# A change to a kernel

A Trainium2 kernel in raw Bass. Each change is traced through the code before it is run; then its result is given, and at the end why.

## The inputs

From the reference program:

~~~python
kernel_name = 'mk_prb_d1_jaxref_r4_321df6'
_drawn_inputs = setup_inputs
def setup_inputs(seed: int=0):
    np.random.seed(seed)
    _w = jnp.asarray
    def _L0_attn_setup():
        import jax, jax.numpy as jnp
        import numpy as np
        NUM_HEADS = 16
        ROPE_BASE = 10000.0
        def _rotate_half(x):
            half = x.shape[-1] // 2
            x1, x2 = (x[..., :half], x[..., half:])
            return jnp.concatenate((-x2, x1), axis=-1)
        def _rope_cos_sin(seq_len, dim, dtype):
            inv_freq = 1.0 / ROPE_BASE ** (jnp.arange(0, dim, 2, dtype=jnp.float32) / dim)
            t = jnp.arange(seq_len, dtype=jnp.float32)
            freqs = jnp.einsum('i,j->ij', t, inv_freq)
            emb = jnp.concatenate((freqs, freqs), axis=-1)
            return (emb.astype(dtype), None)
        key = jax.random.key(seed)
        k1, k2, k3 = jax.random.split(key, 3)
        B, S, D = (4, 256, 512)
        return {'hidden_states': jax.random.normal(k1, (B, S, D), dtype=jnp.float32), 'w_qkv': jax.random.normal(k2, (3 * D, D), dtype=jnp.float32) * 0.02, 'b_qkv': jax.random.normal(k3, (3 * D,), dtype=jnp.float32) * 0.02}
    _L0_attn_in = _L0_attn_setup()
    def _L0_ffn_setup():
        import jax, jax.numpy as jnp
        import numpy as np
        GROUP_SIZE = 64
        def ternary_quant(w_fp32, g=GROUP_SIZE):
            w = w_fp32.astype(jnp.bfloat16)
            w_g = w.reshape(-1, g)
            scale = jnp.clip(jnp.mean(jnp.abs(w_g), axis=-1, keepdims=True), 1e-08, None)
            q = jnp.clip(jnp.round(w_g / scale), -1, 1)
            w_hat = (q * scale).reshape(w.shape)
            return w + jax.lax.stop_gradient(w_hat - w)
        def rms_norm(x):
            eps = jnp.finfo(x.dtype).eps.astype(jnp.float32)
            xf = x.astype(jnp.float32)
            inv = jax.lax.rsqrt(jnp.mean(xf * xf, axis=-1, keepdims=True) + eps)
            return (xf * inv).astype(x.dtype)
        key = jax.random.key(seed)
        k1, k2, k3 = jax.random.split(key, 3)
        B, S, D = (2, 512, 512)
        H = 4 * D
        x = jax.random.normal(k1, (B, S, D), dtype=jnp.float32).astype(jnp.bfloat16)
        w_gate_up = jax.random.normal(k2, (2 * H, D), dtype=jnp.float32) * 0.02
        w_proj = jax.random.normal(k3, (D, H), dtype=jnp.float32) * 0.02
        return {'x': x, 'w_gate_up': w_gate_up, 'w_proj': w_proj}
    _L0_ffn_in = _L0_ffn_setup()
    _d = {'L0_attn_hidden_states': _L0_attn_in['hidden_states'], 'L0_attn_w_qkv': _L0_attn_in['w_qkv'], 'L0_attn_b_qkv': _L0_attn_in['b_qkv'], 'L0_ffn_w_gate_up': _L0_ffn_in['w_gate_up'], 'L0_ffn_w_proj': _L0_ffn_in['w_proj']}
    _x0 = _d['L0_attn_hidden_states']
    _d['L0_attn_hidden_states'] = jax.random.normal(jax.random.fold_in(jax.random.key(seed), 1), (1, 4096, 512), dtype=_x0.dtype)
    del _x0
    return _d
def setup_inputs(seed=0):
    import zlib
    import numpy as np
    out = dict(_drawn_inputs(seed))
    spreads = {}
    factors = {'L0_attn_w_qkv': 2.983, 'L0_attn_b_qkv': 3.284}
    for name, (base, spread) in spreads.items():
        noise = np.random.default_rng([zlib.crc32(name.encode()), seed]).standard_normal(out[name].shape)
        drawn = base * np.exp(spread * noise) if base else spread * noise
        out[name] = jnp.asarray(drawn.astype(out[name].dtype))
    for name, factor in factors.items():
        out[name] = (out[name] * factor).astype(out[name].dtype)
    return out
~~~

## The kernel

This version passes the check below. Parts that the changes do not touch are left out, as marked.

~~~python
from contextlib import ExitStack
import numpy as np
import concourse.bass as bass
from concourse import mybir
ALU = mybir.AluOpType
ACT = mybir.ActivationFunctionType
AX = mybir.AxisListType
F32 = mybir.dt.float32
F32R = mybir.dt.float32r
BF16 = mybir.dt.bfloat16
P = 128
T = 4096
D = 512
HEADS = 16
HD = D // HEADS
HID = 4 * D
G = 512
NG = T // G
TPG = G // P
NT = T // P
KT = D // P
HT = HID // P
QKT = 2 * D // P
QUANT = 2 * HID * KT * P // P + HT * D
QC = QUANT // G
QPG = QC // NG
QGROUP = 64
GU_COLS = 2 * HT * KT * P
DMA = 16
MASKED = -1.0e30
SCALE = 1.0 / float(np.sqrt(np.float32(HD)))
LN_EPS = 1e-5
RMS_EPS = float(np.finfo(np.float32).eps)
ROT = [(i + HD // 2) % HD for i in range(HD)]
def declare(nc):
    dram = lambda name, shape, dt: nc.dram_tensor(name, shape, dt, kind="Internal").ap()
# ... lines 37 to 41 left out
        y=dram("y_heads", [HEADS, P, NT, HD], F32),
    )
class Own:
    def __init__(self, eng, sem, start=0):
        self.eng, self.sem, self.start, self.n = eng, sem, start, 0
    def step(self, ins):
        self.n += 1
        ins.then_inc(self.sem, 1)
        self.eng.wait_ge(self.sem, self.start + self.n)
def constants(nc, ctx, K):
    sb = lambda name, shape, dt: ctx.enter_context(nc.sbuf_tensor(name, shape, dt))
    K["ident"] = sb("ident", [P, P], F32)
    K["identb"] = sb("identb", [P, P], BF16)
    K["mask_q"] = sb("mask_q", [P, P], BF16)
    K["mask_k"] = sb("mask_k", [P, P], BF16)
    K["block1"] = sb("block1", [P, P], BF16)
    K["fold"] = sb("fold", [P, HD], F32)
    K["ones"] = sb("ones", [P, 1], F32)
    K["ones_hd"] = sb("ones_hd", [P, HD], F32)
    K["pick"] = sb("pick", [P, 1], F32)
    K["zeros"] = sb("zeros", [P, G], BF16)
    K["const_step"] = ctx.enter_context(nc.semaphore("const_step"))
    K["const_ready"] = ctx.enter_context(nc.semaphore("const_ready"))
    with nc.Block() as block:
        @block.gpsimd
        def _(pool):
            own = Own(pool, K["const_step"])
            own.step(pool.memset(K["ident"][:, :], 0.0))
            own.step(pool.memset(K["identb"][:, :], 0.0))
            own.step(pool.memset(K["mask_q"][:, :], 0.0))
            own.step(pool.memset(K["mask_k"][:, :], 0.0))
            own.step(pool.memset(K["fold"][:, :], 0.0))
            own.step(pool.memset(K["block1"][:, :], 0.0))
            own.step(pool.memset(K["block1"][0:QGROUP, 0:QGROUP], 1.0))
            own.step(pool.memset(K["block1"][QGROUP:P, QGROUP:P], 1.0))
            own.step(pool.memset(K["ones"][:, :], 1.0))
            own.step(pool.memset(K["ones_hd"][:, :], 1.0))
            own.step(pool.memset(K["pick"][:, :], 0.0))
            for a in range(P // HD):
                own.step(pool.memset(K["pick"][a * HD:a * HD + 1, :], 1.0))
            own.step(pool.memset(K["zeros"][:, :], 0.0))
            for m in (K["ident"], K["identb"]):
                own.step(pool.affine_select(out=m[:, :], in_=m[:, :], compare_op=ALU.not_equal, fill=1.0,
                                            base=0, pattern=[[-1, P]], channel_multiplier=1))
            own.step(pool.affine_select(out=K["mask_q"][:, :], in_=K["mask_q"][:, :], compare_op=ALU.is_ge,
                                        fill=MASKED, base=0, pattern=[[-1, P]], channel_multiplier=1))
            own.step(pool.affine_select(out=K["mask_k"][:, :], in_=K["mask_k"][:, :], compare_op=ALU.is_ge,
                                        fill=MASKED, base=0, pattern=[[1, P]], channel_multiplier=-1))
            for a in range(P // HD):
                own.step(pool.affine_select(out=K["fold"][:, :], in_=K["fold"][:, :],
                                            compare_op=ALU.not_equal, fill=1.0, base=-HD * a,
                                            pattern=[[-1, HD]], channel_multiplier=1))
def project(nc, K, S, x, w_qkv, b_qk, b_v, rope, w_mlp):
    ctx = ExitStack()
    with ctx:
        sb = lambda name, shape, dt: ctx.enter_context(nc.sbuf_tensor(name, shape, dt))
        ps = lambda name, shape, dt: ctx.enter_context(nc.psum_tensor(name, shape, dt))
        sem = lambda name: ctx.enter_context(nc.semaphore(name))
# ... lines 100 to 164 left out
        dve_step = sem("dve_step")
# ... lines 166 to 168 left out
        WQ_CHUNKS = KT * 3 * D // cols
# ... lines 170 to 244 left out
        def ternary(dve, own, g, k):
# ... lines 246 to 251 left out
            own.step(dve.tensor_tensor(wh[:, :], wks[:, :], wg[j][:, :], ALU.mult))
            dve.tensor_tensor(wd[j][:, :], wh[:, :], wb[j][:, :], ALU.subtract).then_inc(wd_ready, 1)
        NORM_STEPS = 2 + 5
        GROUP_STEPS = NORM_STEPS + 4 * QPG
        @block.vector
        def _(dve):
            dve.sem_inc(xlo_ready, 2)
            dve.sem_inc(er_ready, 2)
            dve.sem_inc(elo_ready, 2)
            own = Own(dve, dve_step)
            dve.wait_ge(x_loaded[0], DMA)
            norm_stats(dve, own, 0)
            dve.wait_ge(sd_ready, 1)
            norm_apply(dve, own, 0)
            for c in range(WQ_CHUNKS):
                dve.wait_ge(wqkv_hi, c + 1)
                sl = slice(c * cols, (c + 1) * cols)
                dve.tensor_tensor(w_lo_flat[:, sl], wq[c][:, :], w_hi_flat[:, sl].bitcast(F32),
                                  ALU.subtract).then_inc(wqkv_split, 1)
            dve.wait_ge(bias_loaded, 2 * DMA)
            with dve.Fori(0, NG // 2) as i:
                own = Own(dve, dve_step, i * (2 * GROUP_STEPS) + NORM_STEPS)
                for b in range(2):
                    g = 2 * i + b
                    for t in range(TPG):
                        dve.wait_ge(xhi_ready, TPG * g + t + 1)
                        dve.tensor_tensor(x_lo[b][:, :, t * P:(t + 1) * P], tr[t % 2][:, :, :],
                                          x_hi[b][:, :, t * P:(t + 1) * P].bitcast(F32),
                                          ALU.subtract).then_inc(xlo_ready, 1)
                        if t >= 1:
                            v_bias(dve, g, t - 1)
                    v_bias(dve, g, TPG - 1)
                    for e in range(QKT + 2):
                        if e < QKT:
                            dve.wait_ge(e32_ready, QKT * (g + 1) + e + 1)
                            dve.sem_inc(gate, 1)
                            dve.stream_shuffle(rot[e % 2][:, :], e32[e % 2][:, :], ROT).then_inc(rot_ready, 1)
                        if 1 <= e <= QKT:
                            dve.wait_ge(rope_parts, QKT * g + e + 2)
                            dve.wait_ge(elo_ready, QKT * g + e)
                            dve.tensor_tensor(er[(e - 1) % 2][:, :], ec[(e - 1) % 2][:, :], es[(e - 1) % 2][:, :],
                                              ALU.add).then_inc(er_ready, 1)
                        if e >= 2:
                            dve.wait_ge(ehi_ready, QKT * g + e - 1)
                            dve.tensor_tensor(e_lo[e % 2][:, :], er[e % 2][:, :], e_hi[e % 2][:, :].bitcast(F32),
                                              ALU.subtract).then_inc(elo_ready, 1)
                        if 1 <= e <= QPG:
                            ternary(dve, own, g, e - 1)
                        if e == 4:
                            dve.wait_ge(x_loaded[1 - b], DMA * (i + 1 + b))
                            norm_stats(dve, own, 1 - b)
                        if e == 6:
                            dve.wait_ge(sd_ready, g + 2)
                            norm_apply(dve, own, 1 - b)
                assert own.n == 2 * GROUP_STEPS
        @block.scalar
        def _(act):
# ... lines 309 to 318 left out
            with act.Fori(0, NG // 2) as i:
                for b in range(2):
# ... lines 321 to 326 left out
                    for e in range(QKT + 1):
# ... lines 328 to 350 left out
                        if e >= 3:
# ... lines 352 to 355 left out
                            act.activation(wqo[:, k * G:(k + 1) * G], wo[k % 3][:, :],
                                           ACT.Copy).then_inc(wqo_ready, 1)
                        if e == 5:
                            act.wait_ge(var_ready, g + 2)
                            act.activation(sd[:, :], ve[:, :], ACT.Sqrt).then_inc(sd_ready, 1)
        @block.gpsimd
        def _(pool):
            pool.sem_inc(rope_parts, 2)
            pool.sem_inc(wo_ready, 3)
            with pool.Fori(0, NG // 2) as i:
                for b in range(2):
                    g = 2 * i + b
                    for e in range(QKT):
                        if e == 0:
                            pool.wait_ge(cs_loaded[b], (i + 1) * DMA)
                        pool.wait_ge(e32_ready, QKT * (g + 1) + e + 1)
                        pool.wait_ge(er_ready, QKT * g + e + 1)
                        pool.tensor_tensor(ec[e % 2][:, :], e32[e % 2][:, :], cs[b][:, 0, :], ALU.mult)
                        pool.wait_ge(rot_ready, QKT * g + e + 1)
                        pool.tensor_tensor(es[e % 2][:, :], rot[e % 2][:, :], cs[b][:, 1, :],
                                           ALU.mult).then_inc(rope_parts, 1)
                        if e >= 2:
                            k = e - 2
                            pool.wait_ge(wd_ready, QPG * g + k + 1)
                            pool.wait_ge(wqo_ready, QPG * g + k + 1)
                            pool.tensor_tensor(wo[k % 3][:, :], wb[k % 3][:, :], wd[k % 3][:, :],
                                               ALU.add).then_inc(wo_ready, 1)
        @block.tensor
        def _(pe):
# ... lines 385 to 407 left out
            with pe.Fori(0, NG // 2) as i:
                for b in range(2):
# ... lines 410 to 418 left out
                    for e in range(QKT):
# ... lines 420 to 429 left out
                        if e < QPG:
                            pe.wait_ge(wa_ready, QPG * g + e + 2)
                            pe.wait_ge(wm_ready, QPG * g + e + 1)
                            pe.matmul(qs[e % 2][:, :], K["block1"][:, :], wa[e % 3][:, :], start=True,
                                      stop=True).then_inc(qsum_ready, 1)
def mlp(nc, K, S, x):
    ctx = ExitStack()
    with ctx:
        sb = lambda name, shape, dt: ctx.enter_context(nc.sbuf_tensor(name, shape, dt))
        ps = lambda name, shape, dt: ctx.enter_context(nc.psum_tensor(name, shape, dt))
        sem = lambda name: ctx.enter_context(nc.semaphore(name))
# ... lines 441 to 471 left out
        dve_step = sem("m_dve_step")
# ... lines 473 to 476 left out
        def _(sp):
            for s in y_stored:
                sp.sem_inc(s, DMA)
            sp.dma_start(x_hi[:, :, :].bitcast(F32), S["xn"][0, 0]).then_inc(xn_loaded, DMA)
            sp.dma_start(x_lo[:, :, :].bitcast(F32), S["xn"][0, 1]).then_inc(xn_loaded, DMA)
            for c in range(NG):
                sp.dma_start(wt[:, c * cols:(c + 1) * cols].bitcast(F32), S["wt"][c]).then_inc(wt_loaded[c], DMA)
            with sp.Fori(0, NG) as g:
                sp.wait_ge(y_ready, TPG * g + 2)
                sp.dma_start(xr[:, :, :], x[g]).then_inc(xr_loaded, DMA)
                sp.wait_ge(gu_ready, 2 * HT * (g + 1))
                nxt = (g + 1) % NG
                sp.dma_start(x_hi[:, :, :].bitcast(F32), S["xn"][nxt, 0]).then_inc(xn_loaded, DMA)
                sp.dma_start(x_lo[:, :, :].bitcast(F32), S["xn"][nxt, 1]).then_inc(xn_loaded, DMA)
                for t in range(TPG):
                    sp.wait_ge(y_ready, TPG * g + t + 3)
                    sp.dma_start(S["y"][:, :, TPG * g + t, :].rearrange("h p d -> p h d"),
                                 yt[t % 2][:, :].rearrange("p (h d) -> p h d", d=HD)).then_inc(y_stored[t % 2], DMA)
            for b in range(2):
                sp.wait_ge(y_stored[b], (1 + NT // 2) * DMA)
            sp.wait_ge(xn_loaded, 2 * (NG + 1) * DMA)
        @block.tensor
        def _(pe):
            pe.sem_inc(ss_ready, 1)
            def group(g, first):
                for j in range(HT):
                    for u in range(2):
                        at = (2 * j + u) * KT * P
                        if j == 0 and u == 0:
                            pe.wait_ge(xn_loaded, 2 * DMA * (g + 1))
                        if first and at % cols < KT * P:
                            pe.wait_ge(wt_loaded[(at + KT * P - 1) // cols], DMA)
                        pe.wait_ge(hf_ready, HT * g + j + 1)
                        out = gu[2 * (j % 2) + u][:, :]
                        for k in range(KT):
                            w = wt[:, at + k * P:at + (k + 1) * P]
                            pe.matmul(out, w, x_hi[:, k, :], start=(k == 0), stop=False)
                            last = pe.matmul(out, w, x_lo[:, k, :], start=False, stop=(k == KT - 1))
                        last.then_inc(gu_ready, 1)
                for t in range(TPG):
                    tok = slice(t * P, (t + 1) * P)
                    pe.wait_ge(y_ready, TPG * g + t + 1)
                    for j in range(HT):
                        at = GU_COLS + j * D
                        if first and t == 0 and (j == 0 or at % cols < D):
                            pe.wait_ge(wt_loaded[at // cols], DMA)
                        if t == 0:
                            pe.wait_ge(hl_ready, HT * g + j + 3)
                        w = wt[:, at:at + D]
                        pe.matmul(pr[t % 2][:, :], h_hi[:, j, tok], w, start=(j == 0), stop=False)
                        last = pe.matmul(pr[t % 2][:, :], h_lo[:, j, tok], w, start=False, stop=(j == HT - 1))
                    last.then_inc(pr_ready, 1)
                    if t == 0:
                        pe.wait_ge(sqa_step, HT * (g + 1) + 2)
                        for s in range(TPG):
                            last = pe.matmul(pss[:, s:s + 1], sqa[:, s * P:(s + 1) * P], K["ones"][:, :],
                                             start=True, stop=True)
                        last.then_inc(ss_ready, 1)
            group(0, True)
            with pe.Fori(1, NG) as g:
                group(g, False)
        @block.scalar
        def _(act):
            act.sem_inc(sq_ready, 2)
            with act.Fori(0, NG) as g:
                for j in range(HT + 1):
                    if j < HT:
                        act.wait_ge(gu_ready, 2 * (HT * g + j) + 1)
                        act.wait_ge(hf_ready, HT * g + j + 1)
                        act.activation(sg[j % 2][:, :], gu[2 * (j % 2)][:, :], ACT.Silu).then_inc(silu_ready, 1)
                    if j >= 1:
                        act.wait_ge(hf_ready, HT * g + j + 2)
                        act.activation(h_hi[:, j - 1, :], hf[(j - 1) % 2][:, :], ACT.Copy).then_inc(hh_ready, 1)
                        act.wait_ge(sqa_step, HT * g + j)
                        act.activation(sq[(j - 1) % 2][:, :], hf[(j - 1) % 2][:, :],
                                       ACT.Square).then_inc(sq_ready, 1)
                act.wait_ge(ms_ready, g + 1)
                act.activation(sd[:, :], ms[:, :], ACT.Sqrt).then_inc(msd_ready, 1)
        @block.gpsimd
        def _(pool):
            pool.sem_inc(sqa_step, 2)
            with pool.Fori(0, NG) as g:
                for j in range(HT):
                    pool.wait_ge(sq_ready, HT * g + j + 3)
                    if j == 0:
                        pool.wait_ge(ss_ready, g + 1)
                        pool.sem_inc(gate, 1)
                        pool.tensor_copy(sqa[:, :], sq[0][:, :]).then_inc(sqa_step, 1)
                    else:
                        pool.wait_ge(sqa_step, HT * g + j + 2)
                        pool.tensor_tensor(sqa[:, :], sqa[:, :], sq[j % 2][:, :], ALU.add).then_inc(sqa_step, 1)
        DVE_STEPS = 5
        @block.vector
        def _(dve):
            dve.sem_inc(hf_ready, 2)
            dve.sem_inc(hl_ready, 2)
            dve.sem_inc(y_ready, 2)
            with dve.Fori(0, NG) as g:
                own = Own(dve, dve_step, DVE_STEPS * g)
                for j in range(HT + 1):
                    if j < HT:
                        dve.wait_ge(silu_ready, HT * g + j + 1)
                        dve.wait_ge(gu_ready, 2 * (HT * g + j) + 2)
                        dve.wait_ge(sq_ready, HT * g + j + 1)
                        dve.wait_ge(hl_ready, HT * g + j + 1)
                        dve.tensor_tensor(hf[j % 2][:, :], sg[j % 2][:, :], gu[2 * (j % 2) + 1][:, :],
                                          ALU.mult).then_inc(hf_ready, 1)
                    if j >= 1:
                        dve.wait_ge(hh_ready, HT * g + j)
                        dve.tensor_tensor(h_lo[:, j - 1, :], hf[(j - 1) % 2][:, :], h_hi[:, j - 1, :].bitcast(F32),
                                          ALU.subtract).then_inc(hl_ready, 1)
                dve.wait_ge(ss_ready, g + 2)
                dve.tensor_scalar(ms[:, :], pss[:, :], 1.0 / HID, RMS_EPS, ALU.mult, ALU.add).then_inc(ms_ready, 1)
                dve.wait_ge(msd_ready, g + 1)
                own.step(dve.reciprocal(r1[:, :], sd[:, :]))
                own.step(dve.tensor_tensor(r2[:, :], r1[:, :], ms[:, :], ALU.mult))
                own.step(dve.scalar_tensor_tensor(out=r3[:, :], in0=r2[:, :], scalar=1.0, in1=sd[:, :],
                                                  op0=ALU.mult, op1=ALU.add))
                own.step(dve.tensor_scalar(r1[:, :], r3[:, :], 0.5, None, ALU.mult))
                own.step(dve.reciprocal(inv[:, :], r1[:, :]))
                dve.wait_ge(xr_loaded, DMA * (g + 1))
                for t in range(TPG):
                    dve.wait_ge(pr_ready, TPG * g + t + 1)
                    dve.wait_ge(y_stored[t % 2], (TPG // 2 * g + t // 2 + 1) * DMA)
                    dve.scalar_tensor_tensor(out=yt[t % 2][:, :], in0=pr[t % 2][:, :], scalar=inv[:, t:t + 1],
                                             in1=xr[:, t, :], op0=ALU.mult, op1=ALU.add).then_inc(y_ready, 1)
def attend(nc, K, S, out):
    QUADS = NG * (NG + 1) // 2
    MAXES = TPG * QUADS
    PER_QUAD = MAXES // QUADS
    LEAD = 12
    AHEAD = LEAD * PER_QUAD
    RING = 6
    BANKS = 3
    BY_PE = {0: (0,), 3: (2,), 4: (2,), 5: (2, 4), 6: (2, 4), 7: (2, 4, 7)}
    COPY_AT = 2
    FOLD_LAG = 2
    ROWS = 3 * HD
    LOADS = 7 * DMA
    LAST_HEAD_GROUPS = 4
    quads = [(g, q) for g in range(NG) for q in range(g + 1)]
    chunks = [(g, t, c) for g in range(NG) for t in range(TPG) for c in range(g + 1)]
    ends = {chunks.index((g, TPG - 1, g)): g for g in range(NG)}
    assert sum(at < AHEAD for at in ends) == LAST_HEAD_GROUPS and 2 * QUADS % RING == 0
    assert 2 * QUADS * TPG % BANKS == 0
# ... lines 622 to 624 left out
    def pool_quads(n):
        both = by_pool + by_pool
        return sum(both[:n]) if n >= 0 else -sum(both[n:])
    def nth(groups, i, b, g):
        return len(groups) * (2 * i + b) + groups.index(g)
    def maxima(n):
        for p in range(AHEAD + PER_QUAD * n, AHEAD + PER_QUAD * (n + 1)):
            yield p, p // MAXES, p % MAXES
    def ended(n):
        found = [(h, ends[c]) for _, h, c in maxima(n) if c in ends]
        assert len(found) <= 1
        return found[0] if found else None
    def closing(n):
        if not 0 <= n < 2 * QUADS:
            return None
        g, q = quads[n % QUADS]
        return (n // QUADS, g) if q == g else None
    def folded(n):
        return closing(n - FOLD_LAG)
    rows_at = {}
    for n in range(2 * QUADS):
        if ended(n):
            at = n + 1
            while folded(at) or at in rows_at:
                at += 1
            rows_at[at] = ended(n)
    assert max(rows_at) < 2 * QUADS
    ctx = ExitStack()
    with ctx:
        sb = lambda name, shape, dt: ctx.enter_context(nc.sbuf_tensor(name, shape, dt))
        ps = lambda name, shape, dt: ctx.enter_context(nc.psum_tensor(name, shape, dt))
        sem = lambda name: ctx.enter_context(nc.semaphore(name))
        kst = [sb(f"kst{b}", [P, T], F32R) for b in range(2)]
        qst = [sb(f"qst{b}", [P, T], F32R) for b in range(2)]
        vh = [sb(f"vh{b}", [P, NT, HD], F32) for b in range(2)]
        yh = [sb(f"yh{b}", [P, NT, HD], F32) for b in range(2)]
        pt = [sb(f"p{b}", [P, TPG, G], F32) for b in range(RING)]
        pmax = sb("pmax", [P, TPG, NG], F32)
        gmax = sb("gmax", [P, TPG], F32)
        nm = [sb(f"nm{b}", [P, TPG, 2], F32) for b in range(2)]
        acc = [sb(f"acc{b}", [P, 2, G], F32) for b in range(2)]
        accs = [sb(f"accs{b}", [P, G], F32) for b in range(2)]
        ot = [sb(f"ot{b}", [P, G], F32) for b in range(2)]
        lt = [sb(f"lt{b}", [P, G], F32) for b in range(2)]
        rec = sb("rec", [P, TPG], F32)
        on = sb("on", [P, TPG, HD], F32)
        st = [ps(f"st{b}", [P, G], F32) for b in range(BANKS)]
        mx = [ps(f"mx{b}", [P, G], F32) for b in range(2)]
        pv = ps("pv", [P, G], F32)
        sums = ps("sums", [P, G], F32)
        misc = ps("misc", [P, G], F32)
        fold = misc[:, 0:TPG * (HD + 1)].rearrange("p (t d) -> p t d", d=HD + 1)
        ones_set = sem("ones_set")
# ... lines 678 to 680 left out
        mx_ready, mx_read = sem("mx_ready"), sem("mx_read")
        nm_ready, nmt_ready, qrow_ready = sem("nm_ready"), sem("nmt_ready"), sem("qrow_ready")
        st_ready, p_ready = sem("st_ready"), sem("p_ready")
        pv_done = sem("pv_done")
# ... lines 685 to 692 left out
        dve_step, pool_step = sem("a_dve_step"), sem("a_pool_step")
        block = ctx.enter_context(nc.Block())
        def width(quad, j):
            g, q = quad
            return slice(j * P if q == g else 0, G)
        @block.sync
        def _(sp):
            def load_qkv(b, h):
                for rows, part in ((0, 0), (1, 0), (2, 1)):
                    sp.dma_start(qst[b][rows * HD:(rows + 1) * HD, :].bitcast(F32), S["qk"][0, part, h]).then_inc(qkv_loaded[b], DMA)
                for rows, part in ((0, 0), (1, 1), (2, 0)):
                    sp.dma_start(kst[b][rows * HD:(rows + 1) * HD, :].bitcast(F32), S["qk"][1, part, h]).then_inc(qkv_loaded[b], DMA)
                sp.dma_start(vh[b][:, :, :], S["v"][h]).then_inc(qkv_loaded[b], DMA)
            sp.sem_inc(out_stored[1], DMA)
            load_qkv(0, 0)
            sp.dma_start(yh[0][:, :, :], S["y"][0]).then_inc(y_loaded[0], DMA)
            out_v = out.rearrange("(t p) (h d) -> h p t d", p=P, d=HD)
            with sp.Fori(0, HEADS // 2) as i:
                sp.wait_ge(pv_done, 2 * QUADS * i + RING)
                load_qkv(1, 2 * i + 1)
                sp.wait_ge(out_stored[1], (i + 1) * DMA)
                sp.dma_start(yh[1][:, :, :], S["y"][2 * i + 1]).then_inc(y_loaded[1], DMA)
                sp.wait_ge(pv_done, 2 * QUADS * i + QUADS + RING)
                nxt = (2 * i + 2) % HEADS
                load_qkv(0, nxt)
                sp.wait_ge(out_ready, 2 * i + 1)
                sp.dma_start(out_v[2 * i], yh[0][:, :, :]).then_inc(out_stored[0], DMA)
                sp.wait_ge(out_stored[0], (i + 1) * DMA)
                sp.dma_start(yh[0][:, :, :], S["y"][nxt]).then_inc(y_loaded[0], DMA)
                sp.wait_ge(out_ready, 2 * i + 2)
                sp.dma_start(out_v[2 * i + 1], yh[1][:, :, :]).then_inc(out_stored[1], DMA)
            sp.wait_ge(out_stored[0], HEADS // 2 * DMA)
            sp.wait_ge(out_stored[1], (HEADS // 2 + 1) * DMA)
            sp.wait_ge(y_loaded[0], (HEADS // 2 + 1) * DMA)
        @block.tensor
        def _(pe):
            pe.sem_inc(pv_done, RING)
            pe.sem_inc(fold_done, 2)
            def max_chunk(k, b, c):
                g, t, kc = chunks[c]
                q = slice(g * G + t * P, g * G + (t + 1) * P)
                w = (t + 1) * P if kc == g else G
                if not isinstance(k, int) or k >= 2:
                    pe.wait_ge(mx_read, k - 1)
                diag = kc == g
                last = pe.matmul(mx[c % 2][:, 0:w], qst[b][0:ROWS, q], kst[b][0:ROWS, kc * G:kc * G + w],
                                 start=True, stop=not diag)
                if diag:
                    last = pe.matmul(mx[c % 2][:, w - P:w], K["identb"][:, :], K["mask_q"][:, :],
                                     start=False, stop=True)
                last.then_inc(mx_ready, 1)
            def turn_maxima(gg, g):
                pe.wait_ge(nm_ready, gg + 1)
                for t in range(TPG):
                    last = pe.transpose(misc[0:2, t * P:(t + 1) * P], nm[g % 2][:, t, :], K["ident"][:, :])
                last.then_inc(nmt_ready, 1)
            def scores(m, r, b, quad, j, gg):
                g, q = quad
                if j == 0 and q == 0:
                    pe.wait_ge(qrow_ready, gg + 1)
                if not isinstance(m, int) or m >= BANKS:
                    pe.wait_ge(p_ready, m - BANKS + 1)
                kb, w, diag, bank = TPG * q + j, width(quad, j), q == g, st[r % BANKS]
                last = pe.matmul(bank[:, w], kst[b][0:ROWS + 2, kb * P:(kb + 1) * P],
                                 qst[b][0:ROWS + 2, g * G + w.start:(g + 1) * G], start=True, stop=not diag)
                if diag:
                    last = pe.matmul(bank[:, w.start:w.start + P], K["identb"][:, :], K["mask_k"][:, :],
                                     start=False, stop=True)
                last.then_inc(st_ready, 1)
            def per_quadrant(bank, r, quad, weights, first):
                g, q = quad
                if first and g == 0:
                    pe.matmul(bank[:, :], K["zeros"][:, 0:P], K["zeros"][:, :], start=True, stop=False,
                              skip_group_check=True)
                for j in range(TPG):
                    w = width(quad, j)
                    last = pe.matmul(bank[j * HD:(j + 1) * HD, w], weights(j), pt[r % RING][:, j, w],
                                     start=(first and g > 0), stop=(q == g), skip_group_check=True)
                return last
            def values(i, n, r, b, quad, gg):
                g, q = quad
                pe.wait_ge(p_ready, TPG * (n + 1))
                if q in BY_PE.get(g, ()):
                    if q == BY_PE[g][0]:
                        pe.wait_ge(sums_copied, nth(summed_groups, i, b, g) + 1)
                    last = per_quadrant(sums, r, quad, lambda j: K["ones_hd"][:, :], q == BY_PE[g][0])
                    if q == BY_PE[g][-1]:
                        last.then_inc(sums_done, 1)
                if q == 0:
                    pe.wait_ge(o_copied, gg + 1)
                last = per_quadrant(pv, r, quad, lambda j: vh[b][:, TPG * q + j, :], q == 0)
                last.then_inc(pv_done, 1)
            def fold_tile(i, b, gg, g, t):
                sources = []
                if t == 0:
                    pe.wait_ge(o_copied, gg + 2)
                if g in pooled_groups:
                    if t == 0:
                        pe.wait_ge(acc_ready, nth(pooled_groups, i, b, g) + 2)
                    sources.append((accs[g % 2], K["ones"][:, :]))
                if g in summed_groups:
                    if t == 0:
                        pe.wait_ge(sums_copied, nth(summed_groups, i, b, g) + 2)
                    sources.append((lt[g % 2], K["pick"][:, :]))
                tok = slice(t * P, (t + 1) * P)
                pe.matmul(fold[:, t, 0:HD], ot[g % 2][:, tok], K["fold"][:, :], start=True, stop=True)
                for a, (src, ones) in enumerate(sources):
                    last = pe.matmul(fold[:, t, HD:HD + 1], src[:, tok], ones, start=(a == 0),
                                     stop=(a == len(sources) - 1))
                if t == TPG - 1:
                    last.then_inc(fold_done, 1)
            pe.wait_ge(ones_set, 2)
            pe.wait_ge(qkv_loaded[0], LOADS)
            waiting = []
            for c in range(AHEAD):
                max_chunk(c, 0, c)
                if c in ends:
                    waiting.append((c + PER_QUAD, ends[c]))
                if waiting and (c == waiting[0][0] or c == AHEAD - 1):
                    g = waiting.pop(0)[1]
                    if g >= 1:
                        pe.wait_ge(qrow_ready, g)
                    turn_maxima(g, g)
            assert not waiting
            for j in range(TPG):
                scores(j, j, 0, (0, 0), j, 0)
            with pe.Fori(0, HEADS // 2) as i:
                group0, quad0 = 2 * NG * i, 2 * QUADS * i
                last_misc = None
                def misc_free():
                    if last_misc is None:
                        pe.wait_ge(qrow_ready, group0 + LAST_HEAD_GROUPS)
                        pe.wait_ge(fold_read, group0 + 1)
                    elif last_misc[0] == "rows":
                        pe.wait_ge(qrow_ready, last_misc[1] + 1)
                    else:
                        pe.wait_ge(fold_read, last_misc[1] + 2)
                for n in range(2 * QUADS):
# ... lines 831 to 843 left out
                        if folded(n):
                            h, g = folded(n)
                            if j == 0:
                                misc_free()
                                last_misc = ("fold", group0 + h * NG + g)
                            fold_tile(i, h, last_misc[1], g, j)
                    values(i, quad0 + n, n, b, quad, gg)
                misc_free()
                last_misc = ("fold", group0 + 2 * NG - 1)
                for t in range(TPG):
                    fold_tile(i, 1, last_misc[1], NG - 1, t)
        @block.scalar
        def _(act):
            act.sem_inc(o_copied, 1)
            act.sem_inc(sums_copied, 1)
            def rows(gg, b, g):
                act.wait_ge(nmt_ready, gg + 1)
                act.activation(qst[b][ROWS:ROWS + 2, g * G:(g + 1) * G], misc[0:2, :], ACT.Copy).then_inc(qrow_ready, 1)
            def exps(i, n, r, quad, blocks):
                for j in blocks:
                    act.wait_ge(st_ready, TPG * n + j + 1)
                    if j == 0 and i is not None:
                        act.wait_ge(pv_done, n + 1)
                        act.wait_ge(sum_done, RING + 2 * sum(by_pool) * i + pool_quads(r - RING + 1))
                    w = width(quad, j)
                    act.activation(pt[r % RING][:, j, w], st[(TPG * r + j) % BANKS][:, w], ACT.Exp,
                                   scale=SCALE).then_inc(p_ready, 1)
            def copies(i, n):
                b, (g, q) = n // QUADS, quads[n % QUADS]
                gg = 2 * NG * i + b * NG + g
                if g in BY_PE and q == BY_PE[g][-1]:
                    act.wait_ge(sums_done, nth(summed_groups, i, b, g) + 1)
                    act.wait_ge(fold_done, gg + 1)
                    act.activation(lt[g % 2][:, :], sums[:, :], ACT.Copy).then_inc(sums_copied, 1)
                if q == g:
                    act.wait_ge(pv_done, 2 * QUADS * i + n + 1 + RING)
                    act.wait_ge(fold_done, gg + 1)
                    act.activation(ot[g % 2][:, :], pv[:, :], ACT.Copy).then_inc(o_copied, 1)
            for g in range(LAST_HEAD_GROUPS):
                rows(g, 0, g)
            exps(None, 0, 0, quads[0], range(TPG))
            with act.Fori(0, HEADS // 2) as i:
                group0, quad0 = 2 * NG * i, 2 * QUADS * i
                for n in range(2 * QUADS):
                    quad = quads[(n + 1) % QUADS]
                    exps(i, quad0 + n + 1, n + 1, quad, range(0, COPY_AT))
                    if n >= 1:
                        copies(i, n - 1)
                    exps(i, quad0 + n + 1, n + 1, quad, range(COPY_AT, TPG))
                    if n in rows_at:
                        h, g = rows_at[n]
                        rows(group0 + h * NG + g, h % 2, g)
                copies(i, 2 * QUADS - 1)
        @block.vector
        def _(dve):
            dve.sem_inc(fold_read, 1)
            def max_chunk(k, c):
                g, t, kc = chunks[c]
                w = (t + 1) * P if kc == g else G
                dve.wait_ge(mx_ready, k + 1)
                dve.reduce_max(pmax[:, t, kc:kc + 1], mx[c % 2][:, 0:w], axis=AX.X).then_inc(mx_read, 1)
            def negate(own, k, gg, g):
                dve.wait_ge(mx_read, k)
                own.step(dve.tensor_reduce(gmax[:, :], pmax[:, :, 0:g + 1], axis=AX.X, op=ALU.max, negate=True))
                if not isinstance(gg, int) or gg >= 2:
                    dve.wait_ge(nmt_ready, gg - 1)
                own.step(dve.tensor_copy(nm[g % 2][:, :, 0].bitcast(F32R), gmax[:, :]))
                dve.tensor_tensor(nm[g % 2][:, :, 1], gmax[:, :], nm[g % 2][:, :, 0],
                                  ALU.subtract).then_inc(nm_ready, 1)
            own = Own(dve, dve_step)
            for c in range(AHEAD):
                max_chunk(c, c)
                if c in ends:
                    negate(own, c + 1, ends[c], ends[c])
            first = own.n
            with dve.Fori(0, HEADS // 2) as i:
                group0 = 2 * NG * i
                own = Own(dve, dve_step, i * (2 * (2 * NG) * 2) + first)
                for n in range(2 * QUADS):
                    for p, h, c in maxima(n):
                        max_chunk(2 * MAXES * i + p, c)
                        if c in ends:
                            negate(own, 2 * MAXES * i + p + 1, group0 + h * NG + ends[c], ends[c])
                    done = [folded(n)] if folded(n) else []
                    if n == 2 * QUADS - 1:
                        done.append((1, NG - 1))
                    for b, g in done:
                        gg = group0 + b * NG + g
                        dve.wait_ge(fold_done, gg + 3)
                        own.step(dve.reciprocal(rec[:, :], fold[:, :, HD]))
                        own.step(dve.tensor_tensor(on[:, :, :], fold[:, :, 0:HD],
                                                   rec[:, :].unsqueeze(2).to_broadcast([P, TPG, HD]), ALU.mult))
                        if g == 0:
                            dve.wait_ge(y_loaded[b], DMA * (i + 1))
                        y = yh[b][:, TPG * g:TPG * (g + 1), :]
                        last = dve.tensor_tensor(y, y, on[:, :, :], ALU.add)
                        last.then_inc(fold_read, 1)
                        if g == NG - 1:
                            dve.wait_ge(fold_read, gg + 2)
                            dve.sem_inc(out_ready, 1)
                assert own.n == 2 * (2 * NG) * 2
        @block.gpsimd
        def _(pool):
            for b in range(2):
                pool.memset(kst[b][ROWS:ROWS + 2, :].bitcast(F32), 1.0).then_inc(ones_set, 1)
            pool.wait_ge(ones_set, 2)
            pool.sem_inc(sum_done, RING)
            pool.sem_inc(acc_ready, 1)
            def add(own, out, a, b):
                own.step(pool.tensor_tensor(out, a, b, ALU.add))
            def adds(quad):
                g, q = quad
                return 4 if q == g else 1 if q == 0 else 2
            steps = 2 * sum(adds(quad) for quad, p in zip(quads, by_pool) if p)
            with pool.Fori(0, HEADS // 2) as i:
                group0, quad0 = 2 * NG * i, 2 * QUADS * i
                own = Own(pool, pool_step, steps * i)
                for n in range(2 * QUADS):
                    b, (g, q) = n // QUADS, quads[n % QUADS]
                    gg = group0 + b * NG + g
                    e, a = pt[n % RING], acc[g % 2]
                    if by_pool[n % QUADS]:
                        if q == g:
                            for j in range(TPG):
                                pool.wait_ge(p_ready, TPG * (quad0 + n) + j + 1)
                                w = width((g, q), j)
                                add(own, a[:, j % 2, w], a[:, j % 2, w], e[:, j, w])
                        elif q == 0:
                            pool.wait_ge(p_ready, TPG * (quad0 + n) + 4)
                            pool.wait_ge(acc_ready, nth(pooled_groups, i, b, g) + 1)
                            add(own, a[:, :, :], e[:, 0:2, :], e[:, 2:4, :])
                        else:
                            pool.wait_ge(p_ready, TPG * (quad0 + n) + 2)
                            add(own, a[:, :, :], a[:, :, :], e[:, 0:2, :])
                            pool.wait_ge(p_ready, TPG * (quad0 + n) + 4)
                            add(own, a[:, :, :], a[:, :, :], e[:, 2:4, :])
                        pool.sem_inc(sum_done, 1)
                    if q == g and g in pooled_groups:
                        pool.wait_ge(fold_done, gg + 1)
                        pool.tensor_tensor(accs[g % 2][:, :], a[:, 0, :], a[:, 1, :], ALU.add).then_inc(acc_ready, 1)
                assert own.n == steps
def _rope_tables():
# ... lines 986 to 990 left out
    rows = np.tile(both, (1, 1, P // HD))
    return np.ascontiguousarray(rows.reshape(2, NG, G, P).transpose(1, 3, 0, 2)).astype(np.float32)
def build(nc, x, w_qkv, b_qk, b_v, w_mlp, rope, out):
    S = declare(nc)
    K = {}
# ... lines 996 to 1002 left out
def kernel(L0_attn_hidden_states, L0_attn_w_qkv, L0_attn_b_qkv, L0_ffn_w_gate_up, L0_ffn_w_proj):
# ... lines 1004 to 1016 left out
    args = [nc.dram_tensor(n, a.shape, mybir.dt.from_np(a.dtype), kind="ExternalInput").ap() for n, a in arrays.items()]
    out = nc.dram_tensor("out", (T, D), F32, kind="ExternalOutput").ap()
# ... lines 1019 to 1022 left out
~~~

## The check

Each version is built for the chip and then run in the instruction-level simulator with its race detector on. The run must end, and the outputs must be finite and agree with the reference within bounds. A version can fail by a data race, a semaphore race, a deadlock, NaN or inf, wrong values, a read of memory that it has not written, or a refusal by the build. The simulator fills memory that was never written with NaN and refuses most reads of bytes that still belong to an earlier tile.

## Change 1, to the kernel above

~~~diff
--- before.py
+++ after.py
@@ -45,8 +45,12 @@
     def __init__(self, eng, sem, start=0):
         self.eng, self.sem, self.start, self.n = eng, sem, start, 0
     def step(self, ins):
+        self.later(ins)
+        self.wait()
+    def later(self, ins):
         self.n += 1
         ins.then_inc(self.sem, 1)
+    def wait(self):
         self.eng.wait_ge(self.sem, self.start + self.n)
 def constants(nc, ctx, K):
     sb = lambda name, shape, dt: ctx.enter_context(nc.sbuf_tensor(name, shape, dt))
@@ -610,8 +614,10 @@
     BANKS = 3
     BY_PE = {0: (0,), 3: (2,), 4: (2,), 5: (2, 4), 6: (2, 4), 7: (2, 4, 7)}
     COPY_AT = 2
+    NEGATE_STEPS = 5
     FOLD_LAG = 2
     ROWS = 3 * HD
+    MROWS = 3
     LOADS = 7 * DMA
     LAST_HEAD_GROUPS = 4
     quads = [(g, q) for g in range(NG) for q in range(g + 1)]
@@ -644,7 +650,7 @@
     rows_at = {}
     for n in range(2 * QUADS):
         if ended(n):
-            at = n + 1
+            at = n + 2
             while folded(at) or at in rows_at:
                 at += 1
             rows_at[at] = ended(n)
@@ -659,9 +665,10 @@
         vh = [sb(f"vh{b}", [P, NT, HD], F32) for b in range(2)]
         yh = [sb(f"yh{b}", [P, NT, HD], F32) for b in range(2)]
         pt = [sb(f"p{b}", [P, TPG, G], F32) for b in range(RING)]
-        pmax = sb("pmax", [P, TPG, NG], F32)
+        pmax = [sb(f"pmax{b}", [P, TPG, NG], F32) for b in range(2)]
         gmax = sb("gmax", [P, TPG], F32)
-        nm = [sb(f"nm{b}", [P, TPG, 2], F32) for b in range(2)]
+        rest = sb("rest", [P, TPG], F32)
+        nm = [sb(f"nm{b}", [P, TPG, MROWS], BF16) for b in range(2)]
         acc = [sb(f"acc{b}", [P, 2, G], F32) for b in range(2)]
         accs = [sb(f"accs{b}", [P, G], F32) for b in range(2)]
         ot = [sb(f"ot{b}", [P, G], F32) for b in range(2)]
@@ -744,7 +751,8 @@
             def turn_maxima(gg, g):
                 pe.wait_ge(nm_ready, gg + 1)
                 for t in range(TPG):
-                    last = pe.transpose(misc[0:2, t * P:(t + 1) * P], nm[g % 2][:, t, :], K["ident"][:, :])
+                    last = pe.matmul(misc[0:MROWS, t * P:(t + 1) * P], nm[g % 2][:, t, :], K["identb"][:, :],
+                                     start=True, stop=True)
                 last.then_inc(nmt_ready, 1)
             def scores(m, r, b, quad, j, gg):
                 g, q = quad
@@ -753,35 +761,38 @@
                 if not isinstance(m, int) or m >= BANKS:
                     pe.wait_ge(p_ready, m - BANKS + 1)
                 kb, w, diag, bank = TPG * q + j, width(quad, j), q == g, st[r % BANKS]
-                last = pe.matmul(bank[:, w], kst[b][0:ROWS + 2, kb * P:(kb + 1) * P],
-                                 qst[b][0:ROWS + 2, g * G + w.start:(g + 1) * G], start=True, stop=not diag)
+                last = pe.matmul(bank[:, w], kst[b][0:ROWS + MROWS, kb * P:(kb + 1) * P],
+                                 qst[b][0:ROWS + MROWS, g * G + w.start:(g + 1) * G], start=True, stop=not diag)
                 if diag:
                     last = pe.matmul(bank[:, w.start:w.start + P], K["identb"][:, :], K["mask_k"][:, :],
                                      start=False, stop=True)
                 last.then_inc(st_ready, 1)
-            def per_quadrant(bank, r, quad, weights, first):
+            def per_quadrant(bank, r, quad, weights, first, half):
                 g, q = quad
-                if first and g == 0:
+                if first and g == 0 and half == 0:
                     pe.matmul(bank[:, :], K["zeros"][:, 0:P], K["zeros"][:, :], start=True, stop=False,
                               skip_group_check=True)
                 for j in range(TPG):
-                    w = width(quad, j)
-                    last = pe.matmul(bank[j * HD:(j + 1) * HD, w], weights(j), pt[r % RING][:, j, w],
-                                     start=(first and g > 0), stop=(q == g), skip_group_check=True)
+                    w = slice(max(width(quad, j).start, half * G // 2), (half + 1) * G // 2)
+                    if w.start < w.stop:
+                        last = pe.matmul(bank[j * HD:(j + 1) * HD, w], weights(j), pt[r % RING][:, j, w],
+                                         start=(first and g > 0 and half == 0), stop=(q == g), skip_group_check=True)
                 return last
-            def values(i, n, r, b, quad, gg):
+            def values(i, n, r, b, quad, gg, half):
                 g, q = quad
-                pe.wait_ge(p_ready, TPG * (n + 1))
+                if half == 0:
+                    pe.wait_ge(p_ready, TPG * (n + 1))
                 if q in BY_PE.get(g, ()):
-                    if q == BY_PE[g][0]:
+                    if q == BY_PE[g][0] and half == 0:
                         pe.wait_ge(sums_copied, nth(summed_groups, i, b, g) + 1)
-                    last = per_quadrant(sums, r, quad, lambda j: K["ones_hd"][:, :], q == BY_PE[g][0])
-                    if q == BY_PE[g][-1]:
+                    last = per_quadrant(sums, r, quad, lambda j: K["ones_hd"][:, :], q == BY_PE[g][0], half)
+                    if q == BY_PE[g][-1] and half == 1:
                         last.then_inc(sums_done, 1)
-                if q == 0:
+                if q == 0 and half == 0:
                     pe.wait_ge(o_copied, gg + 1)
-                last = per_quadrant(pv, r, quad, lambda j: vh[b][:, TPG * q + j, :], q == 0)
-                last.then_inc(pv_done, 1)
+                last = per_quadrant(pv, r, quad, lambda j: vh[b][:, TPG * q + j, :], q == 0, half)
+                if half == 1:
+                    last.then_inc(pv_done, 1)
             def fold_tile(i, b, gg, g, t):
                 sources = []
                 if t == 0:
@@ -807,7 +818,7 @@
             for c in range(AHEAD):
                 max_chunk(c, 0, c)
                 if c in ends:
-                    waiting.append((c + PER_QUAD, ends[c]))
+                    waiting.append((c + NEGATE_STEPS + 2, ends[c]))
                 if waiting and (c == waiting[0][0] or c == AHEAD - 1):
                     g = waiting.pop(0)[1]
                     if g >= 1:
@@ -847,7 +858,8 @@
                                 misc_free()
                                 last_misc = ("fold", group0 + h * NG + g)
                             fold_tile(i, h, last_misc[1], g, j)
-                    values(i, quad0 + n, n, b, quad, gg)
+                        if j % 2 == 1:
+                            values(i, quad0 + n, n, b, quad, gg, j // 2)
                 misc_free()
                 last_misc = ("fold", group0 + 2 * NG - 1)
                 for t in range(TPG):
@@ -858,7 +870,7 @@
             act.sem_inc(sums_copied, 1)
             def rows(gg, b, g):
                 act.wait_ge(nmt_ready, gg + 1)
-                act.activation(qst[b][ROWS:ROWS + 2, g * G:(g + 1) * G], misc[0:2, :], ACT.Copy).then_inc(qrow_ready, 1)
+                act.activation(qst[b][ROWS:ROWS + MROWS, g * G:(g + 1) * G], misc[0:MROWS, :], ACT.Copy).then_inc(qrow_ready, 1)
             def exps(i, n, r, quad, blocks):
                 for j in blocks:
                     act.wait_ge(st_ready, TPG * n + j + 1)
@@ -901,29 +913,47 @@
                 g, t, kc = chunks[c]
                 w = (t + 1) * P if kc == g else G
                 dve.wait_ge(mx_ready, k + 1)
-                dve.reduce_max(pmax[:, t, kc:kc + 1], mx[c % 2][:, 0:w], axis=AX.X).then_inc(mx_read, 1)
-            def negate(own, k, gg, g):
-                dve.wait_ge(mx_read, k)
-                own.step(dve.tensor_reduce(gmax[:, :], pmax[:, :, 0:g + 1], axis=AX.X, op=ALU.max, negate=True))
-                if not isinstance(gg, int) or gg >= 2:
-                    dve.wait_ge(nmt_ready, gg - 1)
-                own.step(dve.tensor_copy(nm[g % 2][:, :, 0].bitcast(F32R), gmax[:, :]))
-                dve.tensor_tensor(nm[g % 2][:, :, 1], gmax[:, :], nm[g % 2][:, :, 0],
-                                  ALU.subtract).then_inc(nm_ready, 1)
+                dve.reduce_max(pmax[g % 2][:, t, kc:kc + 1], mx[c % 2][:, 0:w], axis=AX.X).then_inc(mx_read, 1)
+            def negate(own, step, k, gg, g):
+                if not isinstance(k, int) or own.n:
+                    own.wait()
+                parts = nm[g % 2]
+                if step == 0:
+                    dve.wait_ge(mx_read, k)
+                    own.later(dve.tensor_reduce(gmax[:, :], pmax[g % 2][:, :, 0:g + 1], axis=AX.X, op=ALU.max, negate=True))
+                elif step == 1:
+                    if not isinstance(gg, int) or gg >= 2:
+                        dve.wait_ge(nmt_ready, gg - 1)
+                    own.later(dve.tensor_copy(parts[:, :, 0], gmax[:, :]))
+                elif step == 2:
+                    own.later(dve.tensor_tensor(rest[:, :], gmax[:, :], parts[:, :, 0], ALU.subtract))
+                elif step == 3:
+                    own.later(dve.tensor_copy(parts[:, :, 1], rest[:, :]))
+                elif step == 4:
+                    own.later(dve.tensor_tensor(parts[:, :, 2], rest[:, :], parts[:, :, 1], ALU.subtract))
+                    own.wait()
+                    dve.sem_inc(nm_ready, 1)
+            def negations(p):
+                for step in reversed(range(NEGATE_STEPS)):
+                    e = p - 1 - step
+                    if e >= 0 and e % MAXES in ends:
+                        yield step, e // MAXES, ends[e % MAXES], e
             own = Own(dve, dve_step)
             for c in range(AHEAD):
                 max_chunk(c, c)
-                if c in ends:
-                    negate(own, c + 1, ends[c], ends[c])
+                for step, _, g, e in negations(c):
+                    negate(own, step, e + 1, g, g)
             first = own.n
+            assert first == LAST_HEAD_GROUPS * NEGATE_STEPS
             with dve.Fori(0, HEADS // 2) as i:
                 group0 = 2 * NG * i
-                own = Own(dve, dve_step, i * (2 * (2 * NG) * 2) + first)
+                steps = 2 * NG * (NEGATE_STEPS + 2)
+                own = Own(dve, dve_step, i * steps + first)
                 for n in range(2 * QUADS):
                     for p, h, c in maxima(n):
                         max_chunk(2 * MAXES * i + p, c)
-                        if c in ends:
-                            negate(own, 2 * MAXES * i + p + 1, group0 + h * NG + ends[c], ends[c])
+                        for step, eh, g, e in negations(p):
+                            negate(own, step, 2 * MAXES * i + e + 1, group0 + eh * NG + g, g)
                     done = [folded(n)] if folded(n) else []
                     if n == 2 * QUADS - 1:
                         done.append((1, NG - 1))
@@ -941,11 +971,11 @@
                         if g == NG - 1:
                             dve.wait_ge(fold_read, gg + 2)
                             dve.sem_inc(out_ready, 1)
-                assert own.n == 2 * (2 * NG) * 2
+                assert own.n == steps
         @block.gpsimd
         def _(pool):
             for b in range(2):
-                pool.memset(kst[b][ROWS:ROWS + 2, :].bitcast(F32), 1.0).then_inc(ones_set, 1)
+                pool.memset(kst[b][ROWS:ROWS + MROWS, :].bitcast(F32), 1.0).then_inc(ones_set, 1)
             pool.wait_ge(ones_set, 2)
             pool.sem_inc(sum_done, RING)
             pool.sem_inc(acc_ready, 1)
~~~

### Trace

**Step 1: the hunks in order.**
- `Own` splits `step` into `later` (count, increment) and `wait`.
- Constants: `NEGATE_STEPS = 5`, `MROWS = 3`.
- `rows_at` starts at `n + 2` instead of `n + 1`.
- `pmax` becomes two buffers, `rest` is new, `nm` becomes `[P, TPG, 3]` BF16.
- `turn_maxima`: a bf16 matmul by `identb` into `misc[0:3]`.
- `scores` contracts over 99 rows instead of 98.
- `per_quadrant` and `values` take `half`, 256 columns of `pv`/`sums` each.
- The PE prologue turns at `c + 7`; in the loop `values` runs at j = 1 and j = 3.
- ACT `rows` copies three rows.
- DVE `negate` is cut into five steps, scheduled by `negations`; step totals change.
- Pool memsets three rows of `kst`.

**Step 2: do `Own` totals agree?** QUADS = 36, MAXES = 144, PER_QUAD = 4, AHEAD = 48. The ends are 3, 11, 23, 39, 59, 83, 111, 143. Step s of end e runs at p = e + 1 + s. In the prologue, end 39 uses p = 40..44, below 48, so 4 × 5 = 20 and the assert holds. The loop runs p = 48..335; its ends are 59, 83, 111, 143, 147, 155, 167, 183, 203, 227, 255, 287, 291, 299, 311, 327, sixteen of them, the last finishing at 332. The first trip looks back only to e = 43, so 39 is not repeated. 80 + 2 × 16 folds = 112 = 16 × 7. The counts match `assert own.n == steps`.

**Step 3: can a DVE step read unfinished data?** Every `negate` begins with `own.wait()` except when `own.n` is 0 in the prologue, where nothing precedes. In the loop, n = 0 gives the start value, already reached. So gmax → parts 0 → rest → parts 1 → parts 2 are each separated by a wait. The tight place is e = 143 and e = 147: at p = 148 step 4 of group 7 and step 0 of group 0 meet. `reversed(range(NEGATE_STEPS))` gives step 4 first, and `gmax` was last read by step 2 at p = 146. `rest` is rewritten at p = 150, after step 4's own wait. No overlap.

**Step 4: is `pmax` overwritten early?** Step 0 at p = e + 1 follows `max_chunk(e + 1)`, which writes the other parity. Reuse of a parity is closest after group 7: its read is at p = 144, and group 1 writes `pmax[1]` at p = 148, with the wait at step 1 (p = 145) between. `dve.wait_ge(mx_read, k)` with k = e + 1 covers all chunks up to e. An extra increment from chunk e + 1 comes later on the same strict FIFO queue, so it cannot stand in for an earlier one.

**Step 5: `nm` and its consumer.** Step 1 waits `nmt_ready` ≥ gg − 1, meaning the turn of gg − 2. For e = 155 it runs in iteration 27, and gg − 2 (e = 143) is turned at 25. For e = 59 of a later trip, the predecessor e = 311 was turned at 67. `nm_ready` is raised by `dve.sem_inc(nm_ready, 1)` after `own.wait()`, so all three parts have landed. The matmul takes lhsT [128, 3] and rhs [128, 128], both bf16, giving fp32 [3, 128] in one bank, `start=True, stop=True`. Sole contribution, so values are exact. The three bf16 parts preserve the maximum closely; row 98 of `kst` is 1.0 by the memset before `ones_set`, and row 98 of `qst` is written by `rows` before `qrow_ready`. Start partition 96 with three rows stays inside one quadrant. Extra space is some hundred bytes.

**Step 6: prologue deadlock?** PE turns at c = 10, 18, 30, 46. At c = e + 7 it has issued chunk e + 7, and step 4 needs only chunk e + 5. All four entries pop before c = 47. `qrow_ready` ≥ g needs only the preceding ACT `rows`. No cycle.

**Step 7: `rows_at`.** Folds fall at 2, 4, 7, 11, 16, 22, 29, 37, 38, 40, 43, 47, 52, 58, 65. Ends occur at n = 2, 8, 15, 23, 24, 26, 29, 33, 38, 44, 51, 59, 60, 62, 65, 69. The placements become 5, 10, 17, 25, 26, 28, 31, 35, 41, 46, 53, 61, 62, 64, 67, 71. The maximum is 71 < 72. Score deadlines, one quad ahead, are 9 for group 4, 27 for group 7, 35 for the next head, 63 for its group 7: met by 5, 25, 26, 61. ACT's `rows` uses the same table.

**Step 8: the turn inside iteration n + 2.** Step 4 comes at p = e + 5, the first chunk of n + 2. A turn issued before that chunk would hang. The deciding lines (831 to 843) are left out, so the place within j cannot be settled; the prologue's offset of 7 corresponds to the third chunk of n + 2, and nothing printed shows a turn before the chunk.

**Step 9: split `values`, accumulation bits.** For g > 0 the first quad is q = 0 for `pv` and q = 2 for `sums`, never diagonal, so half 0 writes columns 0..255 of all four quadrants with `start`. The Trainium skill's PSUM page says `first_mm` clears the bits of the whole 2 KiB bank on the written quadrants. Half 1 then finds columns 256..511 clear and overwrites, with no start. Later quads accumulate. For g = 0 the zero matmul over the full bank runs in half 0 only, then both halves add. On the diagonal, half 0 skips j = 2 (256..256) and j = 3 (384..256); j = 0 always sets `last`. Half 1 covers 256, 256, 256, 384 onward. All columns are covered exactly once.

**Step 10: split `values`, waiting.** At n with q = 0, half 0 waits `o_copied`, raised by `copies(n − 1)` in ACT's iteration n after exps of blocks 0 and 1 of quad n + 1. PE reaches j = 1 having issued those scores if they lead the j body, itself hidden; `COPY_AT = 2` fits exactly. Score j = 1 needs `p_ready` 4n + 3, produced in ACT's preceding iteration. `copies` needs the fold two groups back: for quad 38 (copy in 39) that is group 7's fold at 37. `pv_done` and `sums_done` rise only in half 1, whose in-order PE matmuls finish after half 0. Thus ring reuse, the copies, and the bank reads stay ordered.

**Step 11: misc and folds.** Folds at 37 and 38 are adjacent; `misc_free` at 38 needs DVE's fold at the end of 37, whose chunks PE has already issued. The turn at 41 after the fold at 40 is the same. The last turn at 71 precedes the closing fold, held by `qrow_ready`.

**Step 12: weighing.** No fault follows from the printed lines. The riskiest new access is half 1 of the first quad without `start`, closed by half 0's bank-wide clear at `start=(first and g > 0 and half == 0)`. The residual risk is the hidden turn position, a possible hang. The forecast is a pass.

Verdict before the run: it passes the check (chance of passing: 83 in 100).

### Result

The version passed the check.

## Why change 1 passed

A near version failed with a data race:

~~~text
RaceCondition: Single-core race (core 0)
READ(pmax) without proper synchronization with prior op WRITE(pmax) which is DVE instruction #1001, but this READ is only synchronized with DVE instructions through #1000.
Prior Instruction I-10019 : DVE TensorReduce wait:S[mx_ready]>=5 out=[dt.float32@pmax_set:[[32, 128], [1, 1]]] in=[dt.float32@mx0_set:[[512, 128], [1, 512]]] op=AluOpType.max axis=AxisListType.X  update:S[mx_read]++1
Current Instruction I-10022 : DVE TensorReduce wait:S[mx_read]>=4 out=[dt.float32@gmax_set:[[4, 128], [1, 4]]] in=[dt.float32@pmax_set:[[32, 128], [8, 4], [1, 1]]] op=AluOpType.max axis=AxisListType.X negate=True  update:S[a_dve_step]++1
~~~

From that version to this one:

~~~diff
--- before.py
+++ after.py
@@ -666,5 +666,5 @@
         yh = [sb(f"yh{b}", [P, NT, HD], F32) for b in range(2)]
         pt = [sb(f"p{b}", [P, TPG, G], F32) for b in range(RING)]
-        pmax = sb("pmax", [P, TPG, NG], F32)
+        pmax = [sb(f"pmax{b}", [P, TPG, NG], F32) for b in range(2)]
         gmax = sb("gmax", [P, TPG], F32)
         rest = sb("rest", [P, TPG], F32)
@@ -777,5 +777,5 @@
                     if w.start < w.stop:
                         last = pe.matmul(bank[j * HD:(j + 1) * HD, w], weights(j), pt[r % RING][:, j, w],
-                                         start=(first and g > 0), stop=(q == g), skip_group_check=True)
+                                         start=(first and g > 0 and half == 0), stop=(q == g), skip_group_check=True)
                 return last
             def values(i, n, r, b, quad, gg, half):
@@ -914,11 +914,12 @@
                 w = (t + 1) * P if kc == g else G
                 dve.wait_ge(mx_ready, k + 1)
-                dve.reduce_max(pmax[:, t, kc:kc + 1], mx[c % 2][:, 0:w], axis=AX.X).then_inc(mx_read, 1)
+                dve.reduce_max(pmax[g % 2][:, t, kc:kc + 1], mx[c % 2][:, 0:w], axis=AX.X).then_inc(mx_read, 1)
             def negate(own, step, k, gg, g):
-                own.wait()
+                if not isinstance(k, int) or own.n:
+                    own.wait()
                 parts = nm[g % 2]
                 if step == 0:
                     dve.wait_ge(mx_read, k)
-                    own.later(dve.tensor_reduce(gmax[:, :], pmax[:, :, 0:g + 1], axis=AX.X, op=ALU.max, negate=True))
+                    own.later(dve.tensor_reduce(gmax[:, :], pmax[g % 2][:, :, 0:g + 1], axis=AX.X, op=ALU.max, negate=True))
                 elif step == 1:
                     if not isinstance(gg, int) or gg >= 2:
~~~

The easiest place to break is `negations`, which delays `negate` step 0 until p = e + 1, after `max_chunk` for that chunk has been issued.

For e = 3, chunk 4 is group 1's (g 1, t 0, kc 0). In the near version it wrote `pmax[:, t, kc:kc + 1]`, column 0 of t 0, which group 0's step 0 reads through `pmax[:, :, 0:g + 1]`. The message names this pair: I-10019, waiting `S[mx_ready]>=5`, is chunk 4, and I-10022, waiting `S[mx_read]>=4`, is group 0's step 0. That wait covers chunks 0 to 3; the message says synchronization reaches only DVE #1000, while the write is #1001. A longer wait would order the pair but give t 0 group 1's maximum (not run).

`pmax[g % 2]` in both the write and the read puts chunk 4 in the other buffer. Reuse is safe too: group 7's read at p = 144 is awaited at p = 145, before group 1 writes `pmax[1]` at 148. In the earlier kernel, `negate` ran right after the group's last chunk, so no later chunk came between.

The deciding rule is the message's: same-engine order alone does not synchronize a read with an earlier write. The Trainium skill's VectorE page agrees for read-after-write.

On a chip. No chip run of this version is shown, and a pass in the simulator leaves that open.

The trace in hindsight. The forecast was right. Step 4 decided it: chunk e + 1 precedes the read and "writes the other parity", and the parity's reuse is ordered, with p = 144, 145 and 148 recounted.

Step 3 has one false phrase: in the prologue at `own.n` 0, "where nothing precedes". Five `reduce_max` instructions, chunks 0 to 4, precede; no counted step does, and step 0 gets its order from `dve.wait_ge(mx_read, k)` with k = 4.

The counts 20, 112 and the `rows_at` list recount correctly.

Step 8 left the turn's place within an iteration open, and steps 5, 10 and 11 rest partly on left-out PE loop lines. The pass shows that the run ends in the simulator.

To carry over. When a reduction over a shared buffer is moved behind the next producer on the same engine, check whether that producer writes the bytes still to be read, and that both sides pick the same parity buffer.
